# A change to a kernel

A Trainium2 kernel in Tile. Each change is traced through the code before it is run; then its result is given, and at the end why.

## The inputs

From the reference program:

~~~python
kernel_name = 'mk_gps_d2_gnn_r16_9b443a'
~~~

The reference program's inputs, by name, type and shape:

~~~text
x: float32 [625, 1024]
src: int32 [10000]
dst: int32 [10000]
L0_gnn_rms_w: float32 [1024]
L0_gnn_W_down: float32 [1024, 256]
L0_gnn_Wl: float32 [256, 256]
L0_gnn_Wr: float32 [256, 256]
L0_gnn_att: float32 [4, 64]
L0_gnn_W_up: float32 [256, 1024]
L0_mix_W_q: float32 [1024, 1024]
L0_mix_b_q: float32 [1024]
L0_mix_W_k: float32 [1024, 1024]
L0_mix_b_k: float32 [1024]
L0_mix_W_v: float32 [1024, 1024]
L0_mix_b_v: float32 [1024]
L0_mix_W_o: float32 [1024, 1024]
L0_mix_b_o: float32 [1024]
L0_ffn_w_gate: float32 [256, 1024]
L0_ffn_w_up: float32 [256, 1024]
L0_ffn_w_down: float32 [1024, 256]
L1_gnn_W_self0: float32 [1024, 1024]
L1_gnn_W_neigh0: float32 [1024, 1024]
L1_gnn_b0: float32 [1024]
L1_gnn_W_self1: float32 [1024, 1024]
L1_gnn_W_neigh1: float32 [1024, 1024]
L1_gnn_b1: float32 [1024]
L1_mix_Wq: float32 [1024, 1024]
L1_mix_bq: float32 [1024]
L1_mix_Wk: float32 [1024, 1024]
L1_mix_bk: float32 [1024]
L1_mix_Wv: float32 [1024, 1024]
L1_mix_bv: float32 [1024]
L1_mix_Wo: float32 [1024, 1024]
L1_mix_bo: float32 [1024]
L1_ffn_g1: float32 [1024]
L1_ffn_g2: float32 [1024]
L1_ffn_Wq: float32 [1024, 1024]
L1_ffn_Wkc: float32 [256, 1024]
L1_ffn_Wvc: float32 [256, 1024]
L1_ffn_Wo: float32 [1024, 1024]
L1_ffn_Wr: float32 [8, 1024]
L1_ffn_expert_bias: float32 [8]
L1_ffn_sW1: float32 [1024, 1024]
L1_ffn_sW2: float32 [1024, 1024]
L1_ffn_sW3: float32 [1024, 1024]
L1_ffn_eW1: float32 [8, 1024, 1024]
L1_ffn_eW2: float32 [8, 1024, 1024]
L1_ffn_eW3: float32 [8, 1024, 1024]
~~~

## The kernel

This version passes the check below. Parts that the changes do not touch are left out, as marked.

~~~python
from contextlib import ExitStack
import concourse.bass as bass
import concourse.tile as tile
from concourse import mybir
from concourse.masks import make_identity
from concourse._compat import with_exitstack
FP = mybir.dt.float32
BF = mybir.dt.bfloat16
HF = mybir.dt.float16
I32 = mybir.dt.int32
AF = mybir.ActivationFunctionType
ALU = mybir.AluOpType
AX = mybir.AxisListType
PSUM = bass.MemoryType.PSUM
DRAM = bass.MemoryType.DRAM
N = 625
NT = 5
P = 125
NP = 626
HN = 313
E = 10000
ET = E // P
EN = -(-E // 128)
EF = E // 128
ER = E - EF * 128
D = 1024
KC = D // 128
NE = 8
NB = 17
# ... lines 30 to 32 left out
BIG = 1.5 * 2.0**35
@with_exitstack
def gps_kernel(ctx: ExitStack, tc: tile.TileContext, w: dict, out: bass.AP):
    nc = tc.nc
    const = ctx.enter_context(tc.tile_pool(name="const", bufs=1))
    dram = ctx.enter_context(tc.tile_pool(name="dram", bufs=1, space=DRAM))
    psums = []
    def ps1(name):
        pool, n = psums[-1]
        return pool.tile([128, 512], FP, tag="ps1", name=name, bufs=n)
    def ps2(name):
        return psums[-1][0].tile([128, 2, 512], FP, tag="ps2", name=name, bufs=3)
    ident = const.tile([128, 128], FP, name="ident")
    make_identity(nc, ident)
    eps_ln = const.tile([128, 1], FP, name="eps_ln")
    nc.vector.memset(eps_ln, 1e-5)
    eps_6 = const.tile([128, 1], FP, name="eps_6")
    nc.vector.memset(eps_6, 1e-6)
    blockmask = const.tile([128, 128], FP, name="blockmask")
# ... lines 52 to 55 left out
    def copy(dst, src):
        turn[0] ^= 1
        if turn[0]:
            nc.vector.tensor_copy(dst, src)
        else:
            nc.scalar.activation(dst, src, AF.Copy)
    def rows(pool, src, lo, n, tag, bufs=2):
        t = pool.tile([128, n], FP, tag=tag, name=tag, bufs=bufs)
        nc.sync.dma_start(out=t, in_=src[:, lo:lo + n].to_broadcast([128, n]))
        return t
    class Half:
        def __init__(self, pool, src, c):
            v = src.rearrange("(k p) n -> p k n", p=128)
            self.parts = []
            for i in range(2):
                t = pool.tile([128, 4, 512], FP, tag="w", name="w")
                nc.sync.dma_start(out=t, in_=v[:, 4 * i:4 * i + 4, c * 512:(c + 1) * 512])
                self.parts.append(t)
        def __call__(self, k, lo=0, n=512):
            return self.parts[k // 4][:, k % 4, lo:lo + n]
    def group(dst, pairs):
        for i, (lhsT, rhs) in enumerate(pairs):
            nc.tensor.matmul(dst, lhsT=lhsT, rhs=rhs, start=(i == 0), stop=(i == len(pairs) - 1))
    def feat(name, pairs):
        p = ps2(name)
        for h in range(2):
            group(p[:, h, :HN], [(a, b[:, h * HN:(h + 1) * HN]) for a, b in pairs])
        return p[:, :, :HN]
    def halves(ap):
        return ap.rearrange("p (h n) -> p h n", h=2)
    def nodes(t):
        return slice(t * P, (t + 1) * P)
    def pad(T):
        nc.vector.memset(T[:, :, N:NP], 0.0)
    def transpose_in(T, t, src, finish=None):
        for h in range(2):
            p = ps1("ptr").rearrange("p (c n) -> p c n", c=4)
            for c in range(4):
                k = 4 * h + c
                nc.tensor.transpose(p[:, c, :P], src[:, k * 128:(k + 1) * 128], ident[:P, :P])
            dst = T[:, 4 * h:4 * h + 4, nodes(t)]
            if finish is None:
                copy(dst, p[:, :, :P])
            else:
                finish(dst, p[:, :, :P], h)
    def rows_dma(eng, dst, src):
        eng.dma_start(out=dst[0:112], in_=src[0:112])
        eng.dma_start(out=dst[112:P], in_=src[112:P])
    def norm_stats(pool):
        mv = pool.tile([P, NT, 2], FP, name="mv")
        rstd = pool.tile([P, NT], FP, name="rstd")
        for t in range(NT):
            src = x[:, t, :]
            st = pool.tile([P, 2, 6], FP, tag="st", name="st", bufs=2)
            for h in range(2):
                nc.vector.bn_stats(st[:, h, :], src[:, h * 512:(h + 1) * 512])
            nc.vector.bn_aggr(mv[:, t, :], st)
        nc.scalar.activation(rstd, mv[:, :, 1], AF.Sqrt, bias=eps_ln[:P], scale=1.0)
        nc.vector.reciprocal(rstd, rstd)
        return mv, rstd
    def normed(dst, t, stats):
        mv, rstd = stats
        nc.vector.tensor_scalar(dst, x[:, t, :], mv[:, t, 0:1], rstd[:, t:t + 1],
                                op0=ALU.subtract, op1=ALU.mult)
    def rms(dst, src, scratch):
        nc.scalar.activation(scratch, src, AF.Square, accum_out=dst)
        nc.scalar.activation(dst, dst, AF.Sqrt, bias=eps_6[:P], scale=1.0 / D)
        nc.vector.reciprocal(dst, dst)
    def keys_values(pool, wpool, mid, xnT, c, Wk, bk, Wv, bv, bufs=2):
        wk, wv = Half(wpool, Wk, c), Half(wpool, Wv, c)
        bk_t = rows(pool, bk, c * 512, 512, "bk_t", bufs=1)
        bv_t = rows(pool, bv, c * 512, 512, "bv_t", bufs=1)
        kf = mid([P, NT, 512], "kf")
        v = mid([P, NT, 4, 129], "v")
        nc.vector.memset(v[:, :, :, 128:129], 1.0)
        for t in range(NT):
            pk = ps1("pk")
            group(pk[:P], [(xnT[:, k, nodes(t)], wk(k)) for k in range(KC)])
            kb = pool.tile([P, 512], FP, tag="kb", name="kb", bufs=bufs)
            nc.vector.tensor_tensor(kb, pk[:P], bk_t[:P], op=ALU.add)
            ke = pool.tile([P, 512], FP, tag="ke", name="ke", bufs=bufs)
            nc.scalar.activation(ke, kb, AF.Exp)
            nc.scalar.activation(kb, kb, AF.Relu)
            nc.vector.scalar_tensor_tensor(kf[:, t, :], ke, 1.0, kb, op0=ALU.min, op1=ALU.add)
            pv = ps1("pv")
            group(pv[:P], [(xnT[:, k, nodes(t)], wv(k)) for k in range(KC)])
            nc.vector.tensor_tensor(v[:, t, :, 0:128],
                                    pv[:P].rearrange("p (a b) -> p a b", a=4),
                                    bv_t[:P].rearrange("p (a b) -> p a b", a=4), op=ALU.add)
        kv = pool.tile([128, 4, 256], FP, tag="kv", name="kv", bufs=2)
        for a in range(4):
            pkv = ps1("pkv")
            group(pkv[:, :129], [(kf[:, t, a * 128:(a + 1) * 128], v[:, t, a, :])
                                 for t in range(NT)])
            nc.vector.tensor_tensor(kv[:, a, 0:128], pkv[:, 0:128], blockmask, op=ALU.mult)
            ks = pool.tile([128, 1], FP, tag="ks", name="ks", bufs=2)
            nc.vector.tensor_copy(ks, pkv[:, 128:129])
            nc.vector.tensor_scalar(kv[:, a, 128:256], blockmask, ks, None, op0=ALU.mult)
        return kv
    def queries(pool, wpool, xnT, oT, c, kv, Wq, bq_t, bufs=2):
        wq = Half(wpool, Wq, c)
        for a in range(4):
            m = 4 * c + a
            pq = feat("pq", [(wq(k, a * 128, 128), xnT[:, k, :]) for k in range(KC)])
            qe = pool.tile([128, NP], FP, tag="qe", name="qe", bufs=bufs)
            nc.scalar.activation(halves(qe), pq, AF.Exp, bias=bq_t[:, m:m + 1])
            qf = pool.tile([128, NP], FP, tag="qf", name="qf", bufs=bufs)
            nc.scalar.activation(halves(qf), pq, AF.Relu, bias=bq_t[:, m:m + 1])
            nc.vector.scalar_tensor_tensor(qf, qe, 1.0, qf, op0=ALU.min, op1=ALU.add)
            pd = feat("pd", [(kv[:, a, 128:256], qf)])
            z = pool.tile([128, NP], FP, tag="qe", name="z", bufs=bufs)
            nc.vector.tensor_scalar(halves(z), pd, 1e-6, None, op0=ALU.add)
            nc.vector.reciprocal(z, z)
            po = feat("po", [(kv[:, a, 0:128], qf)])
            nc.vector.tensor_tensor(halves(oT[:, m, :]), po, halves(z), op=ALU.mult)
    def linear_attention(pool, wpool, mid, xnT, oT, Wq, bq, Wk, bk, Wv, bv):
        bq_t = pool.tile([128, KC], FP, name="bq_t")
        nc.sync.dma_start(out=bq_t, in_=bq)
        for c in range(2):
            kv = keys_values(pool, wpool, mid, xnT, c, Wk, bk, Wv, bv)
            queries(pool, wpool, xnT, oT, c, kv, Wq, bq_t)
    graph = ctx.enter_context(ExitStack())
# ... lines 178 to 399 stand in the diff
        nc.sync.dma_start(out=wgu[:, :, 0:256], in_=w["w_gate"].rearrange("(k p) n -> p k n", p=128))
        nc.sync.dma_start(out=wgu[:, :, 256:512], in_=w["w_up"].rearrange("(k p) n -> p k n", p=128))
        wdn = pool.tile([128, 2, D], FP, name="wdn")
        nc.sync.dma_start(out=wdn, in_=w["w_down"].rearrange("(k p) n -> p k n", p=128))
        part = pool.tile([128, 3], FP, name="part")
        views = [wgu[:, :, 0:256], wgu[:, :, 256:512], wdn]
        for i, v in enumerate(views):
            nc.vector.tensor_reduce(part[:, i:i + 1], v, AX.XY, ALU.add, apply_absolute_value=True)
        mean1 = pool.tile([128, 128], FP, name="mean1")
        nc.vector.memset(mean1, 1.0 / (256 * D))
        pm = ps1("pm")
        group(pm[:, 0:3], [(mean1, part)])
        wmean = pool.tile([128, 3], FP, name="wmean")
        nc.vector.tensor_scalar(wmean, pm[:, 0:3], 1e-5, None, op0=ALU.max)
        wscale = pool.tile([128, 3], FP, name="wscale")
        nc.vector.reciprocal(wscale, wmean)
        for i, v in enumerate(views):
            nc.vector.tensor_scalar(v, v, wscale[:, i:i + 1], 1.0, op0=ALU.mult, op1=ALU.min)
            nc.vector.tensor_scalar(v, v, -1.0, MAGIC, op0=ALU.max, op1=ALU.add)
            nc.vector.tensor_scalar(v, v, MAGIC, None, op0=ALU.subtract)
        def quantise(dst, src, r, tag):
            nc.vector.tensor_reduce(r, src, AX.X, ALU.max, apply_absolute_value=True)
            nc.vector.tensor_scalar(r, r, 1e-5, None, op0=ALU.max)
            s = pool.tile([P, 1], FP, tag=tag, name=tag, bufs=2)
            nc.vector.reciprocal(s, r)
            nc.vector.tensor_scalar(s, s, 127.0, None, op0=ALU.mult)
            nc.vector.tensor_scalar(r, r, 1.0 / 127.0, None, op0=ALU.mult)
            nc.vector.tensor_scalar(dst, src, s, 127.0, op0=ALU.mult, op1=ALU.min)
            nc.vector.tensor_scalar(dst, dst, -128.0, MAGIC, op0=ALU.max, op1=ALU.add)
        def unmagic(dst, src, h=0):
            nc.vector.tensor_scalar(dst, src, MAGIC, None, op0=ALU.subtract)
        stats = norm_stats(pool)
        qT = pool.tile([128, KC, N], FP, name="qT")
        rx = pool.tile([P, NT], FP, name="rx")
        rh = pool.tile([P, NT], FP, name="rh")
        for t in range(NT):
            xn = pool.tile([P, D], FP, tag="xn", name="xn", bufs=2)
            normed(xn, t, stats)
            quantise(xn, xn, rx[:, t:t + 1], "sx")
            transpose_in(qT, t, xn, unmagic)
        for t in range(NT):
            pgu = ps1("pgu")
            group(pgu[:P], [(qT[:, k, nodes(t)], wgu[:, k, :]) for k in range(KC)])
# ... lines 443 to 445 left out
            nc.scalar.activation(sg, pgu[:P, 0:256], AF.Sigmoid, scale=rgu[:, 0:1])
# ... lines 447 to 449 left out
            pt = ps1("phT").rearrange("p (c n) -> p c n", c=4)
            for c in range(2):
                nc.tensor.transpose(pt[:, c, :P], sg[:, c * 128:(c + 1) * 128], ident[:P, :P])
            hT = pool.tile([128, 2, P], FP, tag="hT", name="hT", bufs=2)
            unmagic(hT, pt[:, 0:2, :P])
            rd = pool.tile([P, 1], FP, tag="rd", name="rd", bufs=2)
            nc.vector.tensor_scalar(rd, wmean[:P, 2:3], rh[:, t:t + 1], None, op0=ALU.mult)
            for c in range(2):
                pp = ps1("pdn")
                group(pp[:P], [(hT[:, k, :], wdn[:, k, c * 512:(c + 1) * 512]) for k in range(2)])
                xc = x[:, t, c * 512:(c + 1) * 512]
                nc.vector.scalar_tensor_tensor(xc, pp[:P], rd, xc, op0=ALU.mult, op1=ALU.add)
    with ExitStack() as st2:
        pool = st2.enter_context(tc.tile_pool(name="l1", bufs=1))
        wpool = st2.enter_context(tc.tile_pool(name="l1w", bufs=4))
        big = st2.enter_context(tc.tile_pool(name="l1b", bufs=4))
        midp = st2.enter_context(tc.tile_pool(name="l1m", bufs=2))
        def mid(shape, name):
            return midp.tile(shape, FP, tag="mid", name=name)
        def bigT(name):
            return big.tile([128, KC, NP], FP, tag="big", name=name)
        ones = pool.tile([P, P], FP, name="ones")
        nc.vector.memset(ones, 1.0)
        for t in range(NT):
            nc.vector.tensor_tensor(CT[:, t, nodes(t)], CT[:, t, nodes(t)], ident[:P, :P], op=ALU.subtract)
        pdeg = ps2("pdeg")
        for h in range(2):
            group(pdeg[:P, h, :HN], [(ones, CT[:, s, h * HN:(h + 1) * HN]) for s in range(NT)])
        dinv = pool.tile([P, NP], FP, name="dinv")
        nc.vector.tensor_scalar(halves(dinv), pdeg[:P, :, :HN], 1.0, None, op0=ALU.max)
        nc.vector.reciprocal(dinv, dinv)
        for s in range(NT):
            nc.vector.tensor_tensor(CT[:, s, :], CT[:, s, :], dinv, op=ALU.mult)
# ... lines 483 to 485 left out
        xn = big.tile([P, NT, D], FP, tag="big", name="xn", padded_shape=[P, NT, D])
        xnT = bigT("xnT")
# ... lines 488 to 503 left out
        z = big.tile([P, NT, D], FP, tag="big", name="z")
# ... lines 505 to 510 left out
        oT = bigT("oT")
        linear_attention(pool, wpool, mid, xnT, oT, w["L1_Wq"], w["L1_bq"], w["L1_Wk"], w["L1_bk"],
                         w["L1_Wv"], w["L1_bv"])
        for c in range(2):
            b1_t = rows(pool, w["b1"], c * 512, 512, "b1_t", bufs=1)
            bo_t = rows(pool, w["L1_bo"], c * 512, 512, "bo_t", bufs=1)
            nc.vector.tensor_tensor(b1_t, b1_t, bo_t, op=ALU.add)
            ws, wo = Half(wpool, w["W_self1"], c), Half(wpool, w["L1_Wo"], c)
            for t in range(NT):
                xc = x[:, t, c * 512:(c + 1) * 512]
                nc.gpsimd.tensor_tensor(xc, xc, b1_t[:P], op=ALU.add)
                pp = ps1("px3")
# ... lines 523 to 527 left out
    wpool = ctx.enter_context(tc.tile_pool(name="moew", bufs=7))
# ... lines 529 to 538 left out
        nc.vector.tensor_tensor(dst, src, g, op=ALU.mult)
    attn = ctx.enter_context(ExitStack())
    pool = attn.enter_context(tc.tile_pool(name="moe", bufs=1))
    big = attn.enter_context(tc.tile_pool(name="moeb", bufs=3))
    def bigT(name):
        return big.tile([128, KC, NP], FP, tag="big", name=name)
# ... lines 545 to 555 left out
    X = big.tile([P, NT, D], FP, tag="big", name="X")
# ... lines 557 to 568 left out
        pk = feat("pkc", [(wkc[:, k, a * 128:(a + 1) * 128], nxT[:, k, :]) for k in range(KC)])
        copy(halves(kcT[:, a, :]), pk)
    for t in range(NT):
        pv = ps1("pvc")
# ... lines 573 to 576 left out
        wq = Half(wpool, w["Wq"], c)
# ... lines 578 to 583 left out
            pT = pool.tile([P, NT, NP], FP, tag="pT", name="pT", bufs=1)
# ... lines 585 to 593 left out
                den = pool.tile([P, 1], FP, tag="den", name="den", bufs=2)
# ... lines 595 to 605 left out
        wo = Half(wpool, w["Wo"], c)
# ... lines 607 to 628 left out
        pl = ps1("plg")
# ... lines 630 to 643 left out
    nc.gpsimd.iota(num, pattern=[[0, NT], [1, NE]], base=-99, channel_multiplier=0,
                   allow_small_or_imprecise_dtypes=True)
# ... lines 646 to 665 left out
    before = pool.tile([P, P], FP, name="before")
# ... lines 667 to 698 left out
    nc.vector.tensor_tensor(rank, rank, first_blk.unsqueeze(1).to_broadcast([P, NT, NE]), op=ALU.add)
# ... lines 700 to 710 left out
    nc.vector.scalar_tensor_tensor(at_s, at_p, float(NB), at_b, op0=ALU.mult, op1=ALU.add)
    token = pool.tile([P, NT], I32, name="token")
    nc.gpsimd.iota(token, pattern=[[P, NT]], base=0, channel_multiplier=1)
# ... lines 714 to 725 left out
    nc.gpsimd.iota(blk, pattern=[[1, NB], [0, NE]], base=0, channel_multiplier=0,
                   allow_small_or_imprecise_dtypes=True)
# ... lines 728 to 733 left out
    count = nc.values_load(meta[0:1, NB:NB + 1], min_val=0, max_val=NB,
                           skip_runtime_bounds_check_because="a sum of eight clamped counts of blocks")
# ... lines 736 to 774 left out
        py = ps2("pyb")
# ... lines 776 to 877 left out
~~~

## The check

Each version is built for the chip and then run in the instruction-level simulator with its race detector on. The run must end, and the outputs must be finite and agree with the reference within bounds. A version can fail by a data race, a semaphore race, a deadlock, NaN or inf, wrong values, a read of memory that it has not written, or a refusal by the build. The simulator fills memory that was never written with NaN and refuses most reads of bytes that still belong to an earlier tile. Tile gives a tile its slot at its first write; tiles of one tag take their slots in the order in which the code first writes them, while other ready work may be reordered; a deadlock over slots is found when the kernel is built.

## Change 1, to the kernel above

~~~diff
--- before.py
+++ after.py
@@ -178,222 +178,456 @@
     gpool = graph.enter_context(tc.tile_pool(name="graph", bufs=1))
     CT = gpool.tile([P, NT, NP], FP, name="CT")
     xrows = w["x"].rearrange("(t p) d -> t p d", p=P)
+    class Stream:
+        def __init__(self):
+            self.open = []
+        def __call__(self, prep=None, pe=None, after=None, after2=None):
+            if prep is not None:
+                prep()
+            for steps in self.open:
+                if steps:
+                    steps.pop(0)()
+            self.open = [steps for steps in self.open if steps]
+            if pe is not None:
+                pe()
+            self.open.append([f for f in (after, after2) if f is not None])
+        def flush(self):
+            while self.open:
+                self()
+                self.open = [steps for steps in self.open if steps]
     with ExitStack() as st0:
+        st0.enter_context(tc.manual_schedule(engines={
+            mybir.EngineType.PE, mybir.EngineType.DVE, mybir.EngineType.Activation,
+            mybir.EngineType.Pool, mybir.EngineType.SP}))
         main = st0.enter_context(tc.tile_pool(name="l0", bufs=1))
         wpool = st0.enter_context(tc.tile_pool(name="l0w", bufs=6))
         big = st0.enter_context(tc.tile_pool(name="l0b", bufs=2))
         midp = st0.enter_context(tc.tile_pool(name="l0m", bufs=4))
+        do = Stream()
         def mid(shape, name):
             return midp.tile(shape, FP, tag="mid", name=name)
         goT = main.tile([128, 2, N], FP, name="goT")
         xl1 = main.tile([P, NT, 4, 65], FP, name="xl1")
-        kvs = []
         bq_t = main.tile([128, KC], FP, name="bq_t")
         scores = dram.tile([128 * 3080, 4], FP, name="scores")
         sview = scores[0:N * N, :].rearrange("(t p s) h -> t p (s h)", t=NT, p=P)
-        xnT = big.tile([128, KC, NP], FP, tag="big", name="xnT")
+        xnT = big.tile([128, KC, NP], FP, tag="big", name="xnT", padded_shape=[128, KC, 640])
         with ExitStack() as edges:
             pool = edges.enter_context(tc.tile_pool(name="l0e", bufs=1))
-            psA = edges.enter_context(tc.tile_pool(name="psA", bufs=1, space=PSUM))
-            psums.append((psA, 3))
-            xin = []
-            for i in range(3):
-                xi = mid([P, 2, D], "xin")
-                for j in range(2 if i < 2 else 1):
-                    rows_dma(nc.sync, xi[:, j, :], xrows[2 * i + j])
-                    xin.append(xi[:, j, :])
+            psA = edges.enter_context(ExitStack())
+            psums.append((psA.enter_context(tc.tile_pool(name="psA", bufs=1, space=PSUM)), 3))
+            xin = big.tile([P, NT, D], FP, tag="big", name="xin")
+            rows_dma(nc.sync, xin[:, 0, :], xrows[0])
             si = pool.tile([128, EN], I32, name="si")
             di = pool.tile([128, EN], I32, name="di")
             for dst, name in ((si, "src"), (di, "dst")):
                 flat = w[name].rearrange("a b -> (a b)")
                 nc.scalar.dma_start(out=dst[:, 0:EF], in_=flat[0:128 * EF].rearrange("(p t) -> p t", t=EF))
                 nc.scalar.dma_start(out=dst[0:ER, EF:EN], in_=flat[128 * EF:E].rearrange("(p t) -> p t", t=1))
+            rw = pool.tile([128, KC], FP, name="rw")
+            nc.scalar.dma_start(out=rw, in_=w["rms_w"])
             wd = wpool.tile([128, KC, 256], FP, tag="w", name="wd")
             nc.sync.dma_start(out=wd, in_=w["W_down"].rearrange("(k p) n -> p k n", p=128))
-            rw = pool.tile([128, KC], FP, name="rw")
-            nc.scalar.dma_start(out=rw, in_=w["rms_w"])
+            for t in range(1, NT):
+                rows_dma(nc.sync, xin[:, t, :], xrows[t])
             wlr = wpool.tile([128, 2, 512], FP, tag="w", name="wlr")
             nc.sync.dma_start(out=wlr[:, :, 0:256], in_=w["gat_Wl"].rearrange("(k p) n -> p k n", p=128))
             nc.sync.dma_start(out=wlr[:, :, 256:512], in_=w["gat_Wr"].rearrange("(k p) n -> p k n", p=128))
             att = pool.tile([128, 256], FP, name="att")
             nc.scalar.dma_start(out=att, in_=w["att"].to_broadcast([128, 256]))
             nc.scalar.dma_start(out=bq_t, in_=w["L0_bq"])
+            places = pool.tile([128, NP], HF, name="places")
+            nc.gpsimd.iota(places, pattern=[[1, NP]], base=0, channel_multiplier=0,
+                           allow_small_or_imprecise_dtypes=True)
             far = pool.tile([128, 440], FP, name="far")
             nc.gpsimd.memset(far, FAR)
-            nc.sync.dma_start(out=scores.rearrange("(p a b) h -> p a (b h)", p=128, a=28),
-                              in_=far.unsqueeze(1).to_broadcast([128, 28, 440]))
+            sf = pool.tile([128, EN], FP, name="sf")
+            df = pool.tile([128, EN], FP, name="df")
+            for dst, src in ((sf, si), (df, di)):
+                nc.vector.memset(dst[:, EF:EN], -1.0)
+                nc.vector.tensor_copy(dst[:, 0:EF], src[:, 0:EF])
+                nc.vector.tensor_copy(dst[0:ER, EF:EN], src[0:ER, EF:EN])
+            up = pool.tile([128, EN], FP, name="up")
+            nc.vector.tensor_scalar(up, df, float(HN), None, op0=ALU.is_ge)
+            dm = pool.tile([128, EN], FP, name="dm")
+            nc.vector.scalar_tensor_tensor(dm, up, -float(HN), df, op0=ALU.mult, op1=ALU.add)
+            nc.vector.tensor_scalar(up, up, 4095.0, 1.0, op0=ALU.mult, op1=ALU.add)
+            at = pool.tile([128, EN], I32, name="at")
+            nc.vector.scalar_tensor_tensor(at, df, float(N), sf, op0=ALU.mult, op1=ALU.add)
             pad(xnT)
-            nc.vector.tensor_tensor(wd, wd, rw.unsqueeze(2).to_broadcast([128, KC, 256]), op=ALU.mult)
             nc.vector.memset(xl1[:, :, :, 64:65], 1.0)
+            rwb = rw.unsqueeze(2).to_broadcast([128, KC, 256])
+            counting = iter([(lo, hi, t) for lo, hi in ((0, 27), (27, 53), (53, EN)) for t in range(lo, hi)])
+            part = {}
+            def count():
+                lo, hi, t = next(counting, (0, 0, 0))
+                if not hi:
+                    return False
+                def prep():
+                    od = pool.tile([128, HN + 1], BF, tag="od", name="od", bufs=3)
+                    nc.vector.tensor_scalar(od, places[:, 0:HN + 1], dm[:, t:t + 1], up[:, t:t + 1],
+                                            op0=ALU.is_equal, op1=ALU.mult)
+                    os = pool.tile([128, NP], BF, tag="os", name="os", bufs=3)
+                    nc.vector.tensor_scalar(os, places, sf[:, t:t + 1], None, op0=ALU.is_equal)
+                    part["od"], part["os"] = od, os
+                def pe():
+                    if t == lo:
+                        part["pc"] = psums[-1][0].tile([128, NT, 512], FP, tag="pct", name="pct", bufs=1)
+                    for j in range(NT):
+                        nc.tensor.matmul(part["pc"][:P, j, :HN], lhsT=part["os"][:, nodes(j)],
+                                         rhs=part["od"][:, :HN], start=(t == lo), stop=(t == hi - 1))
+                def decode():
+                    for j in range(0, NT, 2):
+                        js = slice(j, min(j + 2, NT))
+                        n = js.stop - j
+                        low, high, v = CT[:, js, 0:HN], CT[:, js, HN:NP], part["pc"][:P, js, :HN]
+                        u = pool.tile([P, 2, HN], FP, tag="u", name="u", bufs=1)[:, 0:n, :]
+                        nc.vector.tensor_scalar(u, v, 1728.0, BIG, op0=ALU.subtract, op1=ALU.add)
+                        nc.vector.tensor_scalar(u, u, BIG, None, op0=ALU.subtract)
+                        if lo == 0:
+                            nc.vector.tensor_tensor(low, v, u, op=ALU.subtract)
+                            nc.vector.tensor_scalar(high, u, 1.0 / 4096, None, op0=ALU.mult)
+                        else:
+                            nc.vector.scalar_tensor_tensor(high, u, 1.0 / 4096, high, op0=ALU.mult, op1=ALU.add)
+                            nc.vector.tensor_tensor(u, v, u, op=ALU.subtract)
+                            nc.vector.tensor_tensor(low, low, u, op=ALU.add)
+                    if hi == EN:
+                        for s in range(NT):
+                            nc.vector.tensor_tensor(CT[:, s, nodes(s)], CT[:, s, nodes(s)], ident[:P, :P],
+                                                    op=ALU.add)
+                do(prep, pe, decode if t == hi - 1 else None)
+                return True
             xlr = mid([P, NT, 512], "xlr")
             xl_d = dram.tile([N, 256], FP, name="xl_d")
             xr_d = dram.tile([N, 256], FP, name="xr_d")
             mv = pool.tile([P, NT, 2], FP, name="mv")
             rstd = pool.tile([P, NT], FP, name="rstd")
             r0 = pool.tile([P, NT], FP, name="r0")
-            for t in range(NT):
+            hold = {}
+            def norm(t):
                 st = pool.tile([P, 2, 6], FP, tag="st", name="st", bufs=2)
                 for h in range(2):
-                    nc.vector.bn_stats(st[:, h, :], xin[t][:, h * 512:(h + 1) * 512])
+                    nc.vector.bn_stats(st[:, h, :], xin[:, t, h * 512:(h + 1) * 512])
                 nc.vector.bn_aggr(mv[:, t, :], st)
-                rs, var, rr = rstd[:, t:t + 1], mv[:, t, 1:2], r0[:, t:t + 1]
-                nc.scalar.activation(rs, var, AF.Sqrt, bias=eps_ln[:P], scale=1.0)
+                rs = rstd[:, t:t + 1]
+                nc.scalar.activation(rs, mv[:, t, 1:2], AF.Sqrt, bias=eps_ln[:P], scale=1.0)
                 nc.vector.reciprocal(rs, rs)
-                xn = pool.tile([P, D], FP, tag="xn", name="xn", bufs=1)
-                nc.vector.tensor_scalar(xn, xin[t], mv[:, t, 0:1], rs, op0=ALU.subtract, op1=ALU.mult)
-                transpose_in(xnT, t, xn)
-                nc.vector.scalar_tensor_tensor(rr, var, rs, rs, op0=ALU.mult, op1=ALU.mult)
-                nc.scalar.activation(rr, rr, AF.Sqrt, bias=eps_6[:P], scale=1.0)
-                nc.vector.reciprocal(rr, rr)
-                pd = ps1("pxd")
-                group(pd[:P, :256], [(xnT[:, k, nodes(t)], wd[:, k, :]) for k in range(KC)])
-                xd = pool.tile([P, 256], FP, tag="xd", name="xd", bufs=2)
-                nc.vector.tensor_scalar(xd, pd[:P, :256], rr, None, op0=ALU.mult)
-                pt = ps1("pxdT").rearrange("p (c n) -> p c n", c=4)
-                for c in range(2):
-                    nc.tensor.transpose(pt[:, c, :P], xd[:, c * 128:(c + 1) * 128], ident[:P, :P])
-                xdT = pool.tile([128, 2, P], FP, tag="xdT", name="xdT", bufs=2)
-                copy(xdT, pt[:, 0:2, :P])
-                pl = ps1("plr")
-                group(pl[:P], [(xdT[:, k, :], wlr[:, k, :]) for k in range(2)])
-                nc.scalar.activation(xlr[:, t, :], pl[:P], AF.Copy)
-                rows_dma(nc.scalar, xl_d.rearrange("(t p) e -> t p e", p=P)[t], xlr[:, t, 0:256])
-                rows_dma(nc.scalar, xr_d.rearrange("(t p) e -> t p e", p=P)[t], xlr[:, t, 256:512])
-                nc.vector.tensor_copy(xl1[:, t, :, 0:64],
-                                      xlr[:, t, 0:256].rearrange("p (h e) -> p h e", h=4))
-            sf = pool.tile([128, EN], FP, name="sf")
-            df = pool.tile([128, EN], FP, name="df")
-            for dst, src in ((sf, si), (df, di)):
-                nc.vector.memset(dst[:, EF:EN], -1.0)
-                nc.vector.tensor_copy(dst[:, 0:EF], src[:, 0:EF])
-                nc.vector.tensor_copy(dst[0:ER, EF:EN], src[0:ER, EF:EN])
-            at = pool.tile([128, EN], I32, name="at")
-            nc.vector.scalar_tensor_tensor(at, df, float(N), sf, op0=ALU.mult, op1=ALU.add)
+                nc.vector.tensor_scalar(xin[:, t, :], xin[:, t, :], mv[:, t, 0:1], rs,
+                                        op0=ALU.subtract, op1=ALU.mult)
+            def turn_x(t):
+                do(None, lambda: transpose_in(xnT, t, xin[:, t, :]))
+            def down(t):
+                def prep():
+                    rr, rs = r0[:, t:t + 1], rstd[:, t:t + 1]
+                    nc.vector.scalar_tensor_tensor(rr, mv[:, t, 1:2], rs, rs, op0=ALU.mult, op1=ALU.mult)
+                    nc.scalar.activation(rr, rr, AF.Sqrt, bias=eps_6[:P], scale=1.0)
+                    nc.vector.reciprocal(rr, rr)
+                def pe():
+                    hold["pd"] = ps1("pxd")
+                    group(hold["pd"][:P, :256], [(xnT[:, k, nodes(t)], wd[:, k, :]) for k in range(KC)])
+                def after():
+                    hold["xd"] = pool.tile([P, 256], FP, tag="xd", name="xd", bufs=2)
+                    nc.vector.tensor_scalar(hold["xd"], hold["pd"][:P, :256], r0[:, t:t + 1], None, op0=ALU.mult)
+                do(prep, pe, after)
+            def turn_down(t):
+                def pe():
+                    hold["pt"] = ps1("pxdT").rearrange("p (c n) -> p c n", c=4)
+                    for c in range(2):
+                        nc.tensor.transpose(hold["pt"][:, c, :P], hold["xd"][:, c * 128:(c + 1) * 128],
+                                            ident[:P, :P])
+                def after():
+                    hold["xdT"] = pool.tile([128, 2, P], FP, tag="xdT", name="xdT", bufs=2)
+                    nc.vector.tensor_copy(hold["xdT"], hold["pt"][:, 0:2, :P])
+                do(None, pe, after)
+            def left_right(t):
+                def pe():
+                    hold["pl"] = ps1("plr")
+                    group(hold["pl"][:P], [(hold["xdT"][:, k, :], wlr[:, k, :]) for k in range(2)])
+                def after():
+                    nc.scalar.activation(xlr[:, t, :], hold["pl"][:P], AF.Copy)
+                    rows_dma(nc.scalar, xl_d.rearrange("(t p) e -> t p e", p=P)[t], xlr[:, t, 0:256])
+                    rows_dma(nc.scalar, xr_d.rearrange("(t p) e -> t p e", p=P)[t], xlr[:, t, 256:512])
+                do(None, pe, after)
+            for _ in range(4):
+                count()
+            nc.vector.tensor_tensor(wd, wd, rwb, op=ALU.mult)
+            norm(0)
+            for t in range(NT):
+                turn_x(t)
+                count()
+                if t + 1 < NT:
+                    norm(t + 1)
+                down(t)
+                count()
+                turn_down(t)
+                count()
+                left_right(t)
+            nc.sync.dma_start(out=scores.rearrange("(p a b) h -> p a (b h)", p=128, a=28),
+                              in_=far.unsqueeze(1).to_broadcast([128, 28, 440]))
             def score(dst, m, n, p):
                 nc.vector.scalar_tensor_tensor(m, m, 0.2, m, op0=ALU.mult, op1=ALU.max)
                 nc.vector.tensor_tensor(m, m, att[0:p].unsqueeze(1).to_broadcast([p, n, 256]), op=ALU.mult)
                 nc.vector.tensor_reduce(dst, m.rearrange("p t (h e) -> p t h e", h=4), AX.X, ALU.add)
             es = pool.tile([128, EN, 4], FP, name="es")
-            G = 3
-            for lo in list(range(0, EF, G)) + [EF]:
-                p, n = (128, min(G, EF - lo)) if lo < EF else (ER, 1)
-                a = pool.tile([128, G, 256], FP, tag="ga", name="ga", bufs=2)
-                b = pool.tile([128, G, 256], FP, tag="gb", name="gb", bufs=2)
-                for j in range(n):
-                    for dst, src, ix in ((a, xl_d, si), (b, xr_d, di)):
+            G = 2
+            groups = [(lo, min(G, EF - lo), 128) for lo in range(0, EF, G)] + [(EF, 1, ER)]
+            ab = {}
+            def gather(g, j):
+                lo, n, p = groups[g]
+                if j == 0:
+                    ab[g] = [pool.tile([128, G, 256], FP, tag=k, name=k, bufs=3) for k in ("ga", "gb")]
+                if j < n:
+                    for dst, src, ix in ((ab[g][0], xl_d, si), (ab[g][1], xr_d, di)):
                         nc.gpsimd.indirect_dma_start(
                             out=dst[0:p, j, :], out_offset=None, in_=src[:, :],
                             in_offset=bass.IndirectOffsetOnAxis(ap=ix[0:p, lo + j:lo + j + 1], axis=0))
+            def score_group(g):
+                lo, n, p = groups[g]
+                a, b = ab.pop(g)
                 m = a[0:p, 0:n, :]
                 nc.vector.tensor_tensor(m, m, b[0:p, 0:n, :], op=ALU.add)
                 score(es[0:p, lo:lo + n, :], m, n, p)
-                for j in range(lo, lo + n):
+            def scatter(g, j):
+                lo, n, p = groups[g]
+                if j < n:
                     nc.gpsimd.indirect_dma_start(
-                        out=scores[:, :], out_offset=bass.IndirectOffsetOnAxis(ap=at[0:p, j:j + 1], axis=0),
-                        in_=es[0:p, j, :], in_offset=None)
+                        out=scores[:, :],
+                        out_offset=bass.IndirectOffsetOnAxis(ap=at[0:p, lo + j:lo + j + 1], axis=0),
+                        in_=es[0:p, lo + j, :], in_offset=None)
             own = pool.tile([P, NT, 4], FP, name="own")
-            for t in range(NT):
-                m = pool.tile([P, 1, 256], FP, tag="xd", name="gs", bufs=2)
-                nc.vector.tensor_tensor(m[:, 0, :], xlr[:, t, 0:256], xlr[:, t, 256:512], op=ALU.add)
-                score(own[:, t:t + 1, :], m, 1, P)
-            diagonal = scores[0:N * (N + 1), :].rearrange("(d s) h -> d s h", s=N + 1)[:, 0, :]
-            for t in range(NT):
-                rows_dma(nc.scalar, diagonal[nodes(t), :], own[:, t, :])
-            up = pool.tile([128, EN], FP, name="up")
-            nc.vector.tensor_scalar(up, df, float(HN), None, op0=ALU.is_ge)
-            dm = pool.tile([128, EN], FP, name="dm")
-            nc.vector.scalar_tensor_tensor(dm, up, -float(HN), df, op0=ALU.mult, op1=ALU.add)
-            nc.vector.tensor_scalar(up, up, 4095.0, 1.0, op0=ALU.mult, op1=ALU.add)
-            places = pool.tile([128, NP], HF, name="places")
-            nc.gpsimd.iota(places, pattern=[[1, NP]], base=0, channel_multiplier=0,
-                           allow_small_or_imprecise_dtypes=True)
-            chunks = [(0, 27), (27, 53), (53, EN)]
-            for lo, hi in chunks:
-                pc = psA.tile([128, NT, 512], FP, tag="pct", name="pct", bufs=1)
-                for t in range(lo, hi):
-                    od = pool.tile([128, HN + 1], BF, tag="od", name="od", bufs=3)
-                    nc.vector.tensor_scalar(od, places[:, 0:HN + 1], dm[:, t:t + 1], up[:, t:t + 1],
-                                            op0=ALU.is_equal, op1=ALU.mult)
-                    os = pool.tile([128, NP], BF, tag="os", name="os", bufs=3)
-                    nc.vector.tensor_scalar(os, places, sf[:, t:t + 1], None, op0=ALU.is_equal)
-                    for j in range(NT):
-                        nc.tensor.matmul(pc[:P, j, :HN], lhsT=os[:, nodes(j)], rhs=od[:, :HN],
-                                         start=(t == lo), stop=(t == hi - 1))
-                low, high = CT[:, :, 0:HN], CT[:, :, HN:NP]
-                v = pc[:P, :, :HN]
-                u = pool.tile([P, NT, HN], FP, tag="u", name="u", bufs=1)
-                nc.vector.tensor_scalar(u, v, 1728.0, BIG, op0=ALU.subtract, op1=ALU.add)
-                if lo == 0:
-                    nc.vector.tensor_scalar(u, u, BIG, None, op0=ALU.subtract)
-                    nc.vector.tensor_scalar(high, u, 1.0 / 4096, None, op0=ALU.mult)
-                    nc.vector.tensor_tensor(low, v, u, op=ALU.subtract)
-                else:
-                    nc.vector.tensor_scalar(u, u, BIG, None, op0=ALU.subtract)
-                    nc.vector.scalar_tensor_tensor(high, u, 1.0 / 4096, high, op0=ALU.mult, op1=ALU.add)
-                    nc.vector.tensor_tensor(u, v, u, op=ALU.subtract)
-                    nc.vector.tensor_tensor(low, low, u, op=ALU.add)
-            for t in range(NT):
-                nc.vector.tensor_tensor(CT[:, t, nodes(t)], CT[:, t, nodes(t)], ident[:P, :P], op=ALU.add)
-            kvs = [keys_values(main, wpool, mid, xnT, c, w["L0_Wk"], w["L0_bk"], w["L0_Wv"], w["L0_bv"], bufs=1)
-                   for c in range(2)]
+            def self_loops():
+                for t in range(NT):
+                    m = pool.tile([P, 1, 256], FP, tag="xd", name="gs", bufs=2)
+                    nc.vector.tensor_tensor(m[:, 0, :], xlr[:, t, 0:256], xlr[:, t, 256:512], op=ALU.add)
+                    score(own[:, t:t + 1, :], m, 1, P)
+                    nc.vector.tensor_copy(xl1[:, t, :, 0:64],
+                                          xlr[:, t, 0:256].rearrange("p (h e) -> p h e", h=4))
+                diagonal = scores[0:N * (N + 1), :].rearrange("(d s) h -> d s h", s=N + 1)[:, 0, :]
+                for t in range(NT):
+                    rows_dma(nc.scalar, diagonal[nodes(t), :], own[:, t, :])
+            beat = dict(us=0.0, g=0)
+            def work(us):
+                beat["us"] += us
+                while beat["us"] >= 7.0 * beat["g"] and beat["g"] < len(groups) + 2:
+                    g = beat["g"]
+                    beat["g"] += 1
+                    if g == 1:
+                        self_loops()
+                    if 1 <= g <= len(groups):
+                        score_group(g - 1)
+                    for j in range(G):
+                        if g < len(groups):
+                            gather(g, j)
+                        if g >= 2:
+                            scatter(g - 2, j)
+            states = []
+            def keys_and_values(c, fill):
+                wk, wv = Half(wpool, w["L0_Wk"], c), Half(wpool, w["L0_Wv"], c)
+                bk_t = rows(main, w["L0_bk"], c * 512, 512, "bk_t", bufs=1)
+                bv_t = rows(main, w["L0_bv"], c * 512, 512, "bv_t", bufs=1)
+                kf = mid([P, NT, 512], "kf")
+                v = mid([P, NT, 4, 129], "v")
+                nc.gpsimd.memset(v[:, :, :, 128:129], 1.0)
+                kv = main.tile([128, 4, 256], FP, tag="kv", name="kv", bufs=2)
+                states.append(kv)
+                def key(t):
+                    def pe():
+                        hold["pk", t] = ps1("pk")
+                        group(hold["pk", t][:P], [(xnT[:, k, nodes(t)], wk(k)) for k in range(KC)])
+                    def after():
+                        kb = main.tile([P, 512], FP, tag="kb", name="kb", bufs=1)
+                        nc.vector.tensor_tensor(kb, hold.pop(("pk", t))[:P], bk_t[:P], op=ALU.add)
+                        ke = main.tile([P, 512], FP, tag="ke", name="ke", bufs=1)
+                        nc.scalar.activation(ke, kb, AF.Exp)
+                        nc.scalar.activation(kb, kb, AF.Relu)
+                        hold["k", t] = ke, kb
+                    def after2():
+                        ke, kb = hold.pop(("k", t))
+                        nc.vector.scalar_tensor_tensor(kf[:, t, :], ke, 1.0, kb, op0=ALU.min, op1=ALU.add)
+                    do(None, pe, after, after2)
+                    work(6.9)
+                def value(t):
+                    def pe():
+                        hold["pv", t] = ps1("pv")
+                        group(hold["pv", t][:P], [(xnT[:, k, nodes(t)], wv(k)) for k in range(KC)])
+                    def after():
+                        nc.vector.tensor_tensor(v[:, t, :, 0:128],
+                                                hold.pop(("pv", t))[:P].rearrange("p (a b) -> p a b", a=4),
+                                                bv_t[:P].rearrange("p (a b) -> p a b", a=4), op=ALU.add)
+                    do(None, pe, after)
+                    work(6.9)
+                def state(a):
+                    def pe():
+                        hold["pkv", a] = ps1("pkv")
+                        group(hold["pkv", a][:, :129], [(kf[:, t, a * 128:(a + 1) * 128], v[:, t, a, :])
+                                                        for t in range(NT)])
+                    def after():
+                        pkv = hold.pop(("pkv", a))
+                        nc.vector.tensor_tensor(kv[:, a, 0:128], pkv[:, 0:128], blockmask, op=ALU.mult)
+                        ks = main.tile([128, 1], FP, tag="ks", name="ks", bufs=2)
+                        nc.vector.tensor_copy(ks, pkv[:, 128:129])
+                        nc.vector.tensor_scalar(kv[:, a, 128:256], blockmask, ks, None, op0=ALU.mult)
+                    do(None, pe, after)
+                    work(3.0)
+                for t in range(NT):
+                    key(t)
+                    for _ in range(fill):
+                        if count():
+                            work(1.1)
+                    value(t)
+                    for _ in range(fill):
+                        if count():
+                            work(1.1)
+                return [lambda a=a: state(a) for a in range(4)]
+            work(0.0)
+            states0 = keys_and_values(0, 6)
+            while count():
+                work(1.1)
+            for f in states0:
+                f()
+            states1 = keys_and_values(1, 0)
+            do.flush()
+            psA.close()
             psums.pop()
-        psB = ctx.enter_context(tc.tile_pool(name="psB", bufs=1, space=PSUM, reuse_waits="tile"))
-        psums.append((psB, 2))
+            psB = ctx.enter_context(tc.tile_pool(name="psB", bufs=1, space=PSUM, reuse_waits="tile"))
+            psums.append((psB, 2))
+            lateq = edges.enter_context(tc.tile_pool(name="l0q", bufs=1))
+            oT = big.tile([128, KC, NP], FP, tag="big", name="oT", padded_shape=[128, KC, 640])
+            wq = [Half(wpool, w["L0_Wq"], c) for c in range(2)]
+            wo = []
+            def query(m):
+                def pe():
+                    hold["pq"] = feat("pq", [(wq[m // 4](k, m % 4 * 128, 128), xnT[:, k, :]) for k in range(KC)])
+                def after():
+                    pq = hold["pq"]
+                    qe = lateq.tile([128, NP], FP, tag="qe", name="qe", bufs=1)
+                    nc.scalar.activation(halves(qe), pq, AF.Exp, bias=bq_t[:, m:m + 1])
+                    qf = lateq.tile([128, NP], FP, tag="qf", name="qf", bufs=1)
+                    nc.scalar.activation(halves(qf), pq, AF.Relu, bias=bq_t[:, m:m + 1])
+                    nc.vector.scalar_tensor_tensor(qf, qe, 1.0, qf, op0=ALU.min, op1=ALU.add)
+                    hold["qf"] = qf
+                do(None, pe, after)
+                work(8.5)
+            def answer(m):
+                kv, a = states[m // 4], m % 4
+                def pe():
+                    hold["pdo"] = [feat("pd", [(kv[:, a, 128:256], hold["qf"])]),
+                                   feat("po", [(kv[:, a, 0:128], hold["qf"])])]
+                def after():
+                    pd, po = hold["pdo"]
+                    z = lateq.tile([128, NP], FP, tag="qe", name="z", bufs=1)
+                    nc.vector.tensor_scalar(halves(z), pd, 1e-6, None, op0=ALU.add)
+                    nc.vector.reciprocal(z, z)
+                    nc.vector.tensor_tensor(halves(oT[:, m, :]), po, halves(z), op=ALU.mult)
+                do(None, pe, after)
+                work(3.5)
+            query(0)
+            for f in states1:
+                f()
+            for m in range(KC):
+                if m:
+                    query(m)
+                answer(m)
+                if m == 3 or m == 7:
+                    wo.append(Half(wpool, w["L0_Wo"], m // 4))
+            do.flush()
+            while beat["g"] < len(groups) + 2:
+                work(7.0)
         xpool = ctx.enter_context(tc.tile_pool(name="xpool", bufs=1, side="right", reuse_waits="tile"))
         x = xpool.tile([P, NT, D], FP, name="x")
-        late = st0.enter_context(tc.tile_pool(name="l0q", bufs=1, reuse_waits="tile"))
-        oT = big.tile([128, KC, NP], FP, tag="big", name="oT")
-        for c in range(2):
-            queries(late, wpool, xnT, oT, c, kvs[c], w["L0_Wq"], bq_t)
+        late = st0.enter_context(tc.tile_pool(name="l0r", bufs=1, reuse_waits="tile"))
+        wu = wpool.tile([128, 2, D], FP, tag="w", name="wu")
+        nc.sync.dma_start(out=wu, in_=w["W_up"].rearrange("(k p) n -> p k n", p=128))
         bo_t = rows(late, w["L0_bo"], 0, D, "bo_t", bufs=1)
-        wo = [Half(wpool, w["L0_Wo"], c) for c in range(2)]
         for t in range(NT):
             rows_dma(nc.sync, x[:, t, :], xrows[t])
-            nc.vector.tensor_tensor(x[:, t, :], x[:, t, :], bo_t[:P], op=ALU.add)
-            for c in range(2):
-                xc = x[:, t, c * 512:(c + 1) * 512]
-                pp = ps1("px1")
-                group(pp[:P], [(oT[:, k, nodes(t)], wo[c](k)) for k in range(KC)])
-                nc.vector.tensor_tensor(xc, pp[:P], xc, op=ALU.add)
-        wu = wpool.tile([128, 2, D], FP, tag="w", name="wu")
-        nc.sync.dma_start(out=wu, in_=w["W_up"].rearrange("(k p) n -> p k n", p=128))
-        for t in range(NT):
-            sc = mid([P, N, 4], "sc")
-            rows_dma(nc.scalar, sc.rearrange("p s h -> p (s h)"), sview[t])
+        def mixed(t):
+            def prep():
+                nc.vector.tensor_tensor(x[:, t, :], x[:, t, :], bo_t[:P], op=ALU.add)
+            def pe():
+                hold["px", t] = ps2("px1")
+                for c in range(2):
+                    for k in range(KC):
+                        nc.tensor.matmul(hold["px", t][:P, c, :], lhsT=oT[:, k, nodes(t)], rhs=wo[c](k),
+                                         start=(k == 0), stop=False)
+            do(prep, pe)
+        def load_scores(t):
+            hold["sc", t] = mid([P, N, 4], "sc")
+            rows_dma(nc.gpsimd, hold["sc", t].rearrange("p s h -> p (s h)"), sview[t])
+        def exps(t):
+            sc = hold.pop(("sc", t))
             mx = late.tile([P, 4], FP, tag="mx", name="mx", bufs=2)
             nc.vector.tensor_reduce(mx, sc.rearrange("p s h -> p h s"), AX.X, ALU.max)
             nc.vector.tensor_scalar(mx, mx, -1.0, None, op0=ALU.mult)
             ex = mid([P, 4, N], "ex")
             for h in range(4):
                 nc.scalar.activation(ex[:, h, :], sc[:, :, h], AF.Exp, bias=mx[:, h:h + 1], scale=1.0)
-            pT = mid([P, NT, 4, P], "pT")
+            hold["ex", t] = ex
+        def turn_exps(t):
+            ex, pT = hold.pop(("ex", t)), mid([P, NT, 4, P], "pT")
+            hold["pT", t] = pT
             for s in range(NT):
-                pp = ps1("pexT").rearrange("p (h n) -> p h n", h=4)
+                def pe():
+                    pp = hold["pp"] = ps1("pexT").rearrange("p (h n) -> p h n", h=4)
+                    for h in range(4):
+                        nc.tensor.transpose(pp[:P, h, :P], ex[:, h, nodes(s)], ident[:P, :P])
+                def after(s=s):
+                    nc.vector.tensor_tensor(pT[:, s], hold["pp"][:P, :, :P],
+                                            CT[:, s, nodes(t)].unsqueeze(1).to_broadcast([P, 4, P]),
+                                            op=ALU.mult)
+                do(None, pe, after)
+        def sums(t):
+            pT = hold.pop(("pT", t))
+            def pe():
+                pg4 = hold["pg"] = ps1("pg")[:, :260].rearrange("p (h e) -> p h e", h=4)
                 for h in range(4):
-                    nc.tensor.transpose(pp[:P, h, :P], ex[:, h, nodes(s)], ident[:P, :P])
-                nc.vector.tensor_tensor(pT[:, s], pp[:P, :, :P],
-                                        CT[:, s, nodes(t)].unsqueeze(1).to_broadcast([P, 4, P]),
-                                        op=ALU.mult)
-            pg = ps1("pg")
-            pg4 = pg[:, :260].rearrange("p (h e) -> p h e", h=4)
-            for h in range(4):
-                group(pg4[:P, h, :], [(pT[:, s, h, :], xl1[:, s, h, :]) for s in range(NT)])
-            den = late.tile([P, 4], FP, tag="den", name="den", bufs=2)
-            nc.vector.tensor_scalar(den, pg4[:P, :, 64], 1e-16, None, op0=ALU.add)
-            nc.vector.reciprocal(den, den)
-            go = late.tile([P, 4, 64], FP, tag="go", name="go", bufs=2)
-            nc.vector.tensor_tensor(go, pg4[:P, :, 0:64],
-                                    den.unsqueeze(2).to_broadcast([P, 4, 64]), op=ALU.mult)
-            pt = ps1("pgoT").rearrange("p (c n) -> p c n", c=4)
-            for c in range(2):
-                nc.tensor.transpose(pt[:, c, :P], go.rearrange("p h e -> p (h e)")[:, c * 128:(c + 1) * 128],
-                                    ident[:P, :P])
-            copy(goT[:, :, nodes(t)], pt[:, 0:2, :P])
-            for c in range(2):
-                xc = x[:, t, c * 512:(c + 1) * 512]
-                pp = ps1("px1g")
-                group(pp[:P], [(goT[:, k, nodes(t)], wu[:, k, c * 512:(c + 1) * 512]) for k in range(2)])
-                nc.vector.tensor_tensor(xc, pp[:P], xc, op=ALU.add)
+                    group(pg4[:P, h, :], [(pT[:, s, h, :], xl1[:, s, h, :]) for s in range(NT)])
+            def after():
+                pg4 = hold["pg"]
+                den = late.tile([P, 4], FP, tag="den", name="den", bufs=2)
+                nc.vector.tensor_scalar(den, pg4[:P, :, 64], 1e-16, None, op0=ALU.add)
+                nc.vector.reciprocal(den, den)
+                go = hold["go"] = late.tile([P, 4, 64], FP, tag="go", name="go", bufs=2)
+                nc.vector.tensor_tensor(go, pg4[:P, :, 0:64],
+                                        den.unsqueeze(2).to_broadcast([P, 4, 64]), op=ALU.mult)
+            do(None, pe, after)
+        def turn_sums(t):
+            def pe():
+                pt = hold["pt"] = ps1("pgoT").rearrange("p (c n) -> p c n", c=4)
+                go = hold["go"].rearrange("p h e -> p (h e)")
+                for c in range(2):
+                    nc.tensor.transpose(pt[:, c, :P], go[:, c * 128:(c + 1) * 128], ident[:P, :P])
+            def after():
+                nc.scalar.activation(goT[:, :, nodes(t)], hold["pt"][:, 0:2, :P], AF.Copy)
+            do(None, pe, after)
+        def up_again(t):
+            px = hold.pop(("px", t))
+            def pe():
+                for c in range(2):
+                    for k in range(2):
+                        nc.tensor.matmul(px[:P, c, :], lhsT=goT[:, k, nodes(t)],
+                                         rhs=wu[:, k, c * 512:(c + 1) * 512], start=False, stop=(k == 1))
+            def after():
+                nc.vector.tensor_tensor(x[:, t, :].rearrange("p (c n) -> p c n", c=2), px[:P],
+                                        x[:, t, :].rearrange("p (c n) -> p c n", c=2), op=ALU.add)
+            do(None, pe, after)
+        load_scores(0)
+        load_scores(1)
+        mixed(0)
+        exps(0)
+        mixed(1)
+        for t in range(NT):
+            turn_exps(t)
+            if t + 1 < NT:
+                exps(t + 1)
+            sums(t)
+            if t + 2 < NT:
+                load_scores(t + 2)
+                mixed(t + 2)
+            turn_sums(t)
+            do()
+            up_again(t)
+        do.flush()
     with ExitStack() as st1:
         pool = st1.enter_context(tc.tile_pool(name="q0", bufs=1))
         wgu = pool.tile([128, KC, 512], FP, name="wgu")
~~~

### Trace

1. The diff, in order.
   - `Stream` is new. A call runs `prep`, then pops one pending step from each open entry, then runs `pe`, then queues `after`/`after2`. `flush` drains the queue.
   - `manual_schedule` fixes the order on five engines.
   - `xin` moves from `mid` to `big`; `xnT` and `oT` gain padding.
   - The edge setup (`sf`, `df`, `dm`, `up`, `at`, `places`) moves earlier.
   - `count()` emits one one-hot step with tags `od`, `os`, `pct`. `decode` works two blocks at a time with a smaller `u`.
   - `norm`, `turn_x`, `down`, `turn_down` and `left_right` replace the first loop. They write `xnT`, `xlr`, `xl_d`, `xr_d`.
   - `gather`, `score_group`, `scatter` and `self_loops` are driven by `work(us)`; `ga`/`gb` get 3 bufs and `G` = 2.
   - `keys_and_values` replaces `keys_values`. `psA` closes and `psB` opens inside `edges`. `query`/`answer` use `lateq`.
   - The late phase becomes `mixed`, `load_scores`, `exps`, `turn_exps`, `sums`, `turn_sums`, `up_again`, with `px1` held in `ps2`.

2. Does `count()` emit every edge column once? `EN` = 79. There are 4 before `norm(0)`, 15 in the five-trip loop, and 5*2*6 = 60 in `keys_and_values(0, 6)`, 79 in total. At t=26 `decode` is queued. The call for t=27 first runs `prep` (od, os), then `decode` of the old `part["pc"]`, then `pe` replaces `pc`. The last one, t=78, is decoded by the first state call. `u` is [P,2,313]; js = 0:2, 2:4, 4:5 give n = 2, 2, 1. This closes.

3. PSUM: `psA` holds 3 `ps1` banks plus 5 for `pct`, 8 in all. `psB` holds 2 `ps1` banks plus 3*2 for `ps2`, also 8. `psA.close()` follows `do.flush()`, so no pending step reads an old bank. In `mixed`, px0 and px1 are live when px2 opens. px3 is opened at t=1, after the first `do` of `turn_exps(1)` has run `up_again(0)`'s `after`. Three slots suffice. In each px bank the first matmul has `start` and the up-projection continues without it. The Trainium skill (PSUM) says such a matmul adds where the written bit is set, and no other start touches that bank meanwhile.

4. SBUF in bytes, rounded to 32. Printed const tiles 1088, CT 12544, `l0` 26720 (goT 5024, xl1 5216, bq 32, kv 8192, kb and ke 4096, bk and bv 4096, ks 64), `l0w` 49152, `l0b` 40960, `l0m` 4*10336 = 41344: 171808. `l0e`: seven edge arrays 2240, rw 32, att 1024, places 1280, far 1760, od 1920, os 3840, u 2528, small statistics 256, xd 2048, xdT 2048, es 1280, ga and gb 12288, own 96: 32640. `lateq` adds 5056. The total is 209504 against about 208 KiB. It fits from the printed lines.

5. Slots of `w`, 6 deep: wd 0, wlr 1, wk0 2-3, wv0 4-5, wk1 0-1, wv1 2-3, wq0 4-5, wq1 0-1, wo0 2-3 (m=3), wo1 4-5 (m=7, after queries 0-3), wu 0-1. Every previous reader is earlier in the code. Slots of `mid`, 4 deep: xlr, v0, kf0, v1, then kf1 over xlr, whose readers end in `self_loops` at g=1. Late on, at most sc1, ex0, pT0 and ex1 are live together. `load_scores(2)` comes after `exps(1)`. No slot cycle appears.

6. Late-bound names: does `pe` in `turn_exps` see the wrong `s`? It runs inside the same `do` call, so `s` is current; `after` binds `s=s`. `hold["pp"]` is read by the previous `after` before the next `pe` replaces it. `hold["xd"]` is set before `turn_down`'s `pe`, with or without a counting step between. `kb` has one buffer: `after2` of key t runs in the call for key t+1, and the next `kb` is made one call later. These close.

7. The producers of `xl_d` and `xr_d`. Their only writes are in `left_right`'s `after`: `nc.scalar.activation(xlr[:, t, :], ...)`, then `rows_dma(nc.scalar, xl_d...[t], xlr[:, t, 0:256])` and the same for `xr_d`. For t=0 the step is queued by `do(None, pe, after)` and runs in `turn_x(1)`. For t=2 it runs in `turn_x(3)`. For t=4, the loop ends with `left_right(4)`, so its `after` stays in `do.open`. Does anything drain it before the first gather? The next emitted work is the `scores` fill by `nc.sync.dma_start`, which is no `do` call. Then come function definitions, tiles `es` and `own`, and `work(0.0)`.

8. `work(0.0)` by hand: `beat["us"]` = 0.0, g = 0, and 0 >= 0 holds. g becomes 1 in the dict while the local g stays 0. No `self_loops` or `score_group` runs; for j = 0 and 1, `gather(0, j)` issues indirect reads of `xl_d[:, :]` with `si[0:128, j]` and of `xr_d` with `di[0:128, j]`. The next test 0 >= 7 ends the loop. Only afterwards does `keys_and_values(0, 6)` reach `key(0)`, whose `do` pops the pending `after` of `left_right(4)`.

9. So four gathers precede, in the code, the writes of rows 500 to 624 of both DRAM tiles. Could dependency tracking still place the writes first? Tracking follows the order in which the code emits accesses, so the later write is made to wait for the earlier read, not the reverse; the Pool and Activation orders are fixed too. Rows 0 to 499 were emitted before and are awaited. Could no index reach rows 500 and above? Each tile is gathered with 256 edge endpoints out of 625 nodes, and one fifth of the nodes lie in the missing block. For ordinary graph data some indices certainly land there.

10. Later groups: g=1 is reached at 8.0 µs of budget, after `key(0)`, so `gather(1, ...)` and `self_loops` see complete `xl_d`, `xr_d` and `xlr`. Only group 0 is affected. Its NaN rows would pass through `score_group(0)` into `es`, be scattered into `scores`, and poison the softmax, so nothing later hides them. The diagonal now precedes the scatters; a self-edge would carry the same score, so that reorder is harmless.

11. Weighing: slots, banks, space and closures hold. The missing drain between `left_right(4)` and `work(0.0)` is met on every schedule. The forecast is a read of never-written DRAM rows 500-624 by the first gathers. NaN appearing downstream is the other face of the same fault; the unwritten read comes first.

Verdict before the run: it reads memory that it has not written, or goes out of bounds (chance of passing: 6 in 100).

### Result

The version produced NaN or inf.

~~~text
NonfiniteError: xl_d_151 has 5120 nan elements, 15.625% of the runs that the gather moves
~~~

## Trying a fix

Steps 7 to 9 found it: the NaN in `xl_d_151` belong to rows 500 to 624, whose writes still wait in `do.open` at `work(0.0)`. A gather moves 128*256 = 32768 elements; 5120 are 20 whole rows, 15.625%. `xr_d` shares the fault; one drain mends both.

~~~diff
--- before.py
+++ after.py
@@ -363,4 +363,5 @@
                 count()
                 left_right(t)
+            do.flush()
             nc.sync.dma_start(out=scores.rearrange("(p a b) h -> p a (b h)", p=128, a=28),
                               in_=far.unsqueeze(1).to_broadcast([128, 28, 440]))
~~~

At the loop's end only the `after` of `left_right(4)` is pending, so the flush emits the last `xlr` copy and the four row writes before `gather(0, 0)`, whose reads then wait for them. No tile, bank or byte is added, and the 79 counting steps keep their order. The other hand-offs through `hold` drain before their readers. The remaining risk is a second fault in left-out lines or the tight SBUF total; a pass is likely. Chance of passing: 85 in 100.

The patched version passed the check.

The run confirms the cure: with the added `do.flush()` the version passes; the patched version was not run on a chip. The drain empties a single queued step: the last `after` still follows the `pe` work of `left_right(4)`, but is now emitted before `work(0.0)` instead of in the `do` call of `key(0)`. `xr_d` was never named by a message, but its writes sit in the same step. The printed code shows no other place to mend.

## Why change 1 failed

The deciding rule is how accesses are tracked: a dependency follows the order of emission, so a write emitted after a read cannot feed it. Before the change the `rows_dma` calls for `xl_d` and `xr_d` stood in the body of the straight loop, so all five trips had emitted them before the gather loop.

A chip would be harmed too (not run): the gathers take whatever DRAM held in those rows, and `scatter` puts the resulting scores into `scores`.

The trace in hindsight. The cause was reached, though step 11 expected "a read of never-written DRAM rows" to be reported and the message reports NaN in such a gather. Steps 7 and 8 decided it, and they hold. The result settles step 9's doubt whether an index reaches the missing rows.

Step 5, "wu 0-1", is false: `wu` is one tile of 8192 bytes and takes slot 0 alone.

Step 6, "`after2` of key t runs in the call for key t+1", holds only for c = 1 with t below 4. For c = 0 it runs in the second `count()` call after the key; for c = 1, t = 4 it runs in `do.flush()`.

Step 4 summed the printed tiles only, and the patched version, which adds no tile, was built within the space.

To carry over. When a straight loop becomes a queue of deferred steps, check after the last trip that every pending step writing a buffer is emitted before the first reader outside the queue, here a gather issued by `work(0.0)`.
